# Reordering the engine schedules of the node and MLP phases, and moving the output base row add and store of the X3 phase to GpSimd and ScalarE

A Trainium2 kernel in raw Bass, reviewed for correctness before it was run.

## The reference

~~~python
import numpy as np
import jax
import jax.numpy as jnp
def _softmax(x, axis=-1):
    return jax.nn.softmax(x, axis=axis)
def _gelu(x):
    return jax.nn.gelu(x, approximate=True)
def _silu(x):
    return jax.nn.silu(x)
def _sigmoid(x):
    return jax.nn.sigmoid(x)
def _layernorm(x, axis=-1, eps=1e-05):
    m = jnp.mean(x, axis=axis, keepdims=True)
    v = jnp.var(x, axis=axis, keepdims=True)
    return (x - m) / jnp.sqrt(v + eps)
def _scatter_add(tgt, idx, src, axis=0):
    return tgt.at[idx].add(src)
def _segment_sum(src, seg, n):
    return jax.ops.segment_sum(src, seg, n)
kernel_name = 'mk_gnn_preln_d4_gnn_r32_350206'
def setup_inputs(seed: int=0):
    np.random.seed(seed)
    _w = jnp.asarray
    def _rec_inputs():
        import jax
        import jax.numpy as jnp
        _gk = jax.random.key(seed)
        x = -0.0003713 + 1 * jax.random.normal(jax.random.fold_in(_gk, 1), (50000, 128), jnp.float32)
        src = jax.random.randint(jax.random.fold_in(_gk, 2), (25000,), 0, 50000, jnp.int32)
        dst = jnp.minimum((50000 * jax.random.uniform(jax.random.fold_in(_gk, 3), (25000,)) ** 2.0).astype(jnp.int32), 49999)
        _o = jnp.argsort(dst, stable=True)
        src = src[_o]
        dst = dst[_o]
        edge_weight = jax.random.uniform(jax.random.fold_in(_gk, 12), (25000,), jnp.float32, 0.0, 0.999998)
        return (x, src, dst, edge_weight)
    x, src, dst, edge_weight = _rec_inputs()
    def _L0_gnn_setup():
        import jax, jax.numpy as jnp
        import numpy as np
        N_NODES = 3125
        IN_CH = 128
        HID_CH = 128
        N_EDGES = 50000
        key = jax.random.key(seed)
        k1, k2, k3, k4, k5 = jax.random.split(key, 5)
        x = jax.random.normal(k1, (N_NODES, IN_CH), dtype=jnp.float32)
        edge_index = jax.random.randint(k2, (2, N_EDGES), 0, N_NODES, dtype=jnp.int64)
        W = jax.random.normal(k3, (IN_CH, HID_CH), dtype=jnp.float32) / np.sqrt(IN_CH)
        b = jnp.zeros((HID_CH,), dtype=jnp.float32)
        prelu_a = jnp.full((HID_CH,), 0.25, dtype=jnp.float32)
        return {'x': x, 'edge_index': edge_index, 'W': W, 'b': b, 'prelu_a': prelu_a}
    _L0_gnn_all = _L0_gnn_setup()
    _L0_gnn_in = {k: v for k, v in _L0_gnn_all.items() if k in ('W', 'b', 'prelu_a')}
    del _L0_gnn_all
    def _L1_gnn_setup():
        import jax, jax.numpy as jnp
        import numpy as np
        N_NODES = 3125
        N_EDGES = 20000
        DIM = 128
        key = jax.random.key(seed)
        k1, k2, k3, k4, k5 = jax.random.split(key, 5)
        x = jax.random.normal(k1, (N_NODES, DIM), dtype=jnp.float32)
        edge_index = jax.random.randint(k2, (2, N_EDGES), 0, N_NODES, dtype=jnp.int64)
        edge_weight = jax.random.uniform(k3, (N_EDGES,), dtype=jnp.float32)
        W = jax.random.normal(k4, (DIM, DIM), dtype=jnp.float32) * (1.0 / np.sqrt(DIM))
        b = jax.random.normal(k5, (DIM,), dtype=jnp.float32) * 0.01
        return {'x': x, 'edge_index': edge_index, 'edge_weight': edge_weight, 'W': W, 'b': b}
    _L1_gnn_all = _L1_gnn_setup()
    _L1_gnn_in = {k: v for k, v in _L1_gnn_all.items() if k in ('W', 'b')}
    del _L1_gnn_all
    def _L2_gnn_setup():
        import jax, jax.numpy as jnp
        import numpy as np
        N, E, IN, OUT, H = (3125, 50000, 128, 128, 4)
        C = OUT // H
        NEG_SLOPE = 0.2
        BN_EPS = 1e-05
        key = jax.random.key(seed)
        k = jax.random.split(key, 6)
        x = jax.random.normal(k[0], (N, IN), dtype=jnp.float32)
        edge_index = jax.random.randint(k[1], (2, E), 0, N, dtype=jnp.int64)
        W = jax.random.normal(k[2], (IN, H * C), dtype=jnp.float32) / np.sqrt(IN)
        att_src = jax.random.normal(k[3], (H, C), dtype=jnp.float32) * 0.1
        att_dst = jax.random.normal(k[4], (H, C), dtype=jnp.float32) * 0.1
        gat_bias = jnp.zeros((H * C,), dtype=jnp.float32)
        bn_gamma = jnp.ones((OUT,), dtype=jnp.float32)
        bn_beta = jnp.zeros((OUT,), dtype=jnp.float32)
        return {'x': x, 'edge_index': edge_index, 'W': W, 'att_src': att_src, 'att_dst': att_dst, 'gat_bias': gat_bias, 'bn_gamma': bn_gamma, 'bn_beta': bn_beta}
    _L2_gnn_all = _L2_gnn_setup()
    _L2_gnn_in = {k: v for k, v in _L2_gnn_all.items() if k in ('W', 'att_src', 'att_dst', 'gat_bias', 'bn_gamma', 'bn_beta')}
    del _L2_gnn_all
    def _L3_gnn_setup():
        import jax, jax.numpy as jnp
        import numpy as np
        N_NODES = 50000
        N_EDGES = 18750
        N_IN = 128
        E_H = 256
        N_H = 256
        N_OUT = 128
        key = jax.random.key(seed)
        ks = jax.random.split(key, 8)
        x = jax.random.normal(ks[0], (N_NODES, N_IN), dtype=jnp.float32)
        edge_index = jax.random.randint(ks[1], (2, N_EDGES), 0, N_NODES, dtype=jnp.int64)
        s = lambda fan_in: 1.0 / np.sqrt(fan_in)
        W_e = jax.random.uniform(ks[2], (2 * N_IN, E_H), jnp.float32, -s(2 * N_IN), s(2 * N_IN))
        b_e = jnp.zeros((E_H,), jnp.float32)
        W_n1 = jax.random.uniform(ks[3], (E_H + N_IN, N_H), jnp.float32, -s(E_H + N_IN), s(E_H + N_IN))
        b_n1 = jnp.zeros((N_H,), jnp.float32)
        W_n2 = jax.random.uniform(ks[4], (N_H, N_OUT), jnp.float32, -s(N_H), s(N_H))
        b_n2 = jnp.zeros((N_OUT,), jnp.float32)
        return {'x': x, 'edge_index': edge_index, 'W_e': W_e, 'b_e': b_e, 'W_n1': W_n1, 'b_n1': b_n1, 'W_n2': W_n2, 'b_n2': b_n2}
    _L3_gnn_all = _L3_gnn_setup()
    _L3_gnn_in = {k: v for k, v in _L3_gnn_all.items() if k in ('W_e', 'b_e', 'W_n1', 'b_n1', 'W_n2', 'b_n2')}
    del _L3_gnn_all
    return {'x': x, 'src': src, 'dst': dst, 'edge_weight': edge_weight, 'L0_gnn_W': _L0_gnn_in['W'], 'L0_gnn_b': _L0_gnn_in['b'], 'L0_gnn_prelu_a': _L0_gnn_in['prelu_a'], 'L1_gnn_W': _L1_gnn_in['W'], 'L1_gnn_b': _L1_gnn_in['b'], 'L2_gnn_W': _L2_gnn_in['W'], 'L2_gnn_att_src': _L2_gnn_in['att_src'], 'L2_gnn_att_dst': _L2_gnn_in['att_dst'], 'L2_gnn_gat_bias': _L2_gnn_in['gat_bias'], 'L2_gnn_bn_gamma': _L2_gnn_in['bn_gamma'], 'L2_gnn_bn_beta': _L2_gnn_in['bn_beta'], 'L3_gnn_W_e': _L3_gnn_in['W_e'], 'L3_gnn_b_e': _L3_gnn_in['b_e'], 'L3_gnn_W_n1': _L3_gnn_in['W_n1'], 'L3_gnn_b_n1': _L3_gnn_in['b_n1'], 'L3_gnn_W_n2': _L3_gnn_in['W_n2'], 'L3_gnn_b_n2': _L3_gnn_in['b_n2']}
def reference(x, src, dst, edge_weight, L0_gnn_W, L0_gnn_b, L0_gnn_prelu_a, L1_gnn_W, L1_gnn_b, L2_gnn_W, L2_gnn_att_src, L2_gnn_att_dst, L2_gnn_gat_bias, L2_gnn_bn_gamma, L2_gnn_bn_beta, L3_gnn_W_e, L3_gnn_b_e, L3_gnn_W_n1, L3_gnn_b_n1, L3_gnn_W_n2, L3_gnn_b_n2):
    import jax
    import jax.numpy as jnp
    def _L0_gnn_ref(x, edge_index, W, b, prelu_a):
        import jax, jax.numpy as jnp
        import numpy as np
        N_NODES = 3125
        IN_CH = 128
        HID_CH = 128
        N_EDGES = 50000
        N = x.shape[0]
        loop = jnp.arange(N, dtype=edge_index.dtype)
        src = jnp.concatenate([edge_index[0], loop])
        dst = jnp.concatenate([edge_index[1], loop])
        deg = jax.ops.segment_sum(jnp.ones_like(dst, dtype=x.dtype), dst, num_segments=N)
        dinv = jnp.where(deg > 0, jax.lax.rsqrt(deg), 0.0)
        norm = dinv[src] * dinv[dst]
        xw = x @ W
        msgs = xw[src] * norm[:, None]
        agg = jax.ops.segment_sum(msgs, dst, num_segments=N) + b
        return jnp.where(agg >= 0, agg, prelu_a * agg)
    def _L1_gnn_ref(x, edge_index, edge_weight, W, b):
        import jax, jax.numpy as jnp
        import numpy as np
        N_NODES = 3125
        N_EDGES = 20000
        DIM = 128
        row, col = (edge_index[0], edge_index[1])
        msgs = edge_weight[:, None] * x[row]
        agg = jax.ops.segment_sum(msgs, col, num_segments=x.shape[0])
        return agg @ W.T + b
    def _L2_gnn_ref(x, edge_index, W, att_src, att_dst, gat_bias, bn_gamma, bn_beta):
        import jax, jax.numpy as jnp
        import numpy as np
        N, E, IN, OUT, H = (3125, 50000, 128, 128, 4)
        C = OUT // H
        NEG_SLOPE = 0.2
        BN_EPS = 1e-05
        n = x.shape[0]
        h = (x @ W).reshape(n, H, C)
        loop = jnp.arange(n, dtype=edge_index.dtype)
        src = jnp.concatenate([edge_index[0], loop])
        dst = jnp.concatenate([edge_index[1], loop])
        a_src = jnp.einsum('nhc,hc->nh', h, att_src)
        a_dst = jnp.einsum('nhc,hc->nh', h, att_dst)
        e = jax.nn.leaky_relu(a_src[src] + a_dst[dst], NEG_SLOPE)
        m = jax.ops.segment_max(e, dst, num_segments=n)
        e = jnp.exp(e - m[dst])
        s = jax.ops.segment_sum(e, dst, num_segments=n)
        alpha = e / (s[dst] + 1e-16)
        msg = h[src] * alpha[:, :, None]
        out = jax.ops.segment_sum(msg, dst, num_segments=n).reshape(n, H * C)
        out = out + gat_bias
        mean = jnp.mean(out, axis=0)
        var = jnp.var(out, axis=0)
        out = bn_gamma * (out - mean) * jax.lax.rsqrt(var + BN_EPS) + bn_beta
        return jax.nn.relu(out + x)
    def _L3_gnn_ref(x, edge_index, W_e, b_e, W_n1, b_n1, W_n2, b_n2):
        import jax, jax.numpy as jnp
        import numpy as np
        N_NODES = 50000
        N_EDGES = 18750
        N_IN = 128
        E_H = 256
        N_H = 256
        N_OUT = 128
        src, dest = (edge_index[0], edge_index[1])
        edge_in = jnp.concatenate([x[src], x[dest]], axis=1)
        edge_attr = jax.nn.relu(edge_in @ W_e + b_e)
        msg = jax.nn.relu(jnp.concatenate([x[dest], edge_attr], axis=1) @ W_n1 + b_n1)
        agg = jax.ops.segment_sum(msg, dest, num_segments=x.shape[0])
        return jax.nn.relu(agg @ W_n2 + b_n2)
    edge_index = jnp.stack([src, dst])
    h = jnp.maximum(_layernorm(x, axis=-1), 0.0)
    x = x + _L0_gnn_ref(h, edge_index, L0_gnn_W, L0_gnn_b, L0_gnn_prelu_a)
    h = jnp.maximum(_layernorm(x, axis=-1), 0.0)
    x = x + _L1_gnn_ref(h, edge_index, edge_weight, L1_gnn_W, L1_gnn_b)
    h = jnp.maximum(_layernorm(x, axis=-1), 0.0)
    x = x + _L2_gnn_ref(h, edge_index, L2_gnn_W, L2_gnn_att_src, L2_gnn_att_dst, L2_gnn_gat_bias, L2_gnn_bn_gamma, L2_gnn_bn_beta)
    h = jnp.maximum(_layernorm(x, axis=-1), 0.0)
    x = x + _L3_gnn_ref(h, edge_index, L3_gnn_W_e, L3_gnn_b_e, L3_gnn_W_n1, L3_gnn_b_n1, L3_gnn_W_n2, L3_gnn_b_n2)
    return x
_drawn_inputs = setup_inputs
def setup_inputs(seed=0):
    import zlib
    import numpy as np
    out = dict(_drawn_inputs(seed))
    spreads = {'L0_gnn_b': (0.0, 0.1),
     'L0_gnn_prelu_a': (0.25, 0.6),
     'L2_gnn_gat_bias': (0.0, 0.8),
     'L2_gnn_bn_gamma': (1.0, 0.2),
     'L2_gnn_bn_beta': (0.0, 0.1),
     'L3_gnn_b_e': (0.0, 0.8),
     'L3_gnn_b_n1': (0.0, 0.567),
     'L3_gnn_b_n2': (0.0, 0.1)}
    factors = {'L1_gnn_b': 7.639, 'L2_gnn_att_dst': 7.491, 'L3_gnn_W_e': 3.762}
    for name, (base, spread) in spreads.items():
        noise = np.random.default_rng([zlib.crc32(name.encode()), seed]).standard_normal(out[name].shape)
        drawn = base * np.exp(spread * noise) if base else spread * noise
        out[name] = jnp.asarray(drawn.astype(out[name].dtype))
    for name, factor in factors.items():
        out[name] = (out[name] * factor).astype(out[name].dtype)
    return out
~~~

## The kernel before

This version passed the check below.

Parts that the change does not touch are left out, as marked.

~~~python
import concourse.bass as bass
from concourse import mybir
from contextlib import ExitStack
F32 = mybir.dt.float32
I32 = mybir.dt.int32
ALU = mybir.AluOpType
ACT = mybir.ActivationFunctionType
AX = mybir.AxisListType
N, D = 50000, 128
E = 25000
H, C = 4, 32
HS = C + 1
GW = H * HS + H
EH = 256
EPT = 125
RW = EPT + 1
NT = E // EPT
HT = NT // 2
GT = 4
NGE = NT // GT
SLOTS = NT * RW
ROWS = N + SLOTS
NF = N // 128
MAIN = 128 * NF
TAIL = N - MAIN
GD = 3
NGD = NF // GD
EPS = 1e-5
BIG = float(1 << 20)
LOW = -1e30
# ... lines 31 to 53 left out
class Mem:
# ... lines 55 to 57 left out
    def sb(self, name, shape, dt=F32):
        return self.ctx.enter_context(self.nc.sbuf_tensor(f"{self.tag}_{name}", shape, dt))
    def ps(self, name, shape):
        return self.ctx.enter_context(self.nc.psum_tensor(f"{self.tag}_ps_{name}", shape, F32))
    def sem(self, name):
        s = self.ctx.enter_context(self.nc.semaphore(f"{self.tag}_{name}"))
# ... lines 64 to 128 left out
def phase_prep(nc, m, kp, T, a):
# ... lines 130 to 141 left out
    RT = sb("RT", [128, NF + 1, 2])
# ... lines 143 to 202 left out
    def _(sp):
# ... lines 204 to 208 left out
        sp.dma_start(Ei[1:HT, 0, 0:1], dst2[0:HT - 1, EPT - 1:EPT], allow_slow_non_contiguous=True).then_inc(s_ld, 16)
        sp.dma_start(Ei[:, 1, 0:1], dst2[HT - 1:NT - 1, EPT - 1:EPT], allow_slow_non_contiguous=True).then_inc(s_ld, 16)
        sp.dma_start(Ei[:, 0, RW:RW + 1], dst2[1:HT + 1, 0:1], allow_slow_non_contiguous=True).then_inc(s_ld, 16)
        sp.dma_start(Ei[0:HT - 1, 1, RW:RW + 1], dst2[HT + 1:NT, 0:1], allow_slow_non_contiguous=True).then_inc(s_ld, 16)
        sp.dma_start(kp.w0[:, :], a["L0_gnn_W"]).then_inc(s_w, 16)
        sp.dma_start(w1[:, :], a["L1_gnn_W"]).then_inc(s_w, 16)
# ... lines 215 to 334 left out
def phase_nodes(nc, m, kp, T, a):
    sb, sem = m.sb, m.sem
    X = [sb(f"x{i}", [128, GD, 128]) for i in range(4)]
# ... lines 338 to 343 left out
    Z = [[sb(f"z{w}{i}", [128, GD, 128]) for i in range(2)] for w in range(2)]
# ... lines 345 to 348 left out
    G = [sb(f"g{i}", [128, GD, GW]) for i in range(2)]
# ... lines 350 to 359 left out
    s_ic, s_sc, s_gt, s_rc = sem("idx_copied"), kp.s_scattered, kp.s_gathered, sem("redir_copied")
    def cut(t, g):
        p, n = node_size(g)
        return t[0:p, 0:n, :]
    def pst(b, g, w=128):
        p, n = node_size(g)
        return b[0:p, 0:n * w].rearrange("p (n w) -> p n w", n=n)
# ... lines 367 to 376 left out
    def _(sp):
        def load(g):
# ... lines 379 to 382 left out
            s = g % 4 if known(g) else slot[0]
            sp.dma_start(cut(X[s], g), node_view(a["x"], 128, g)).then_inc(s_x[s], 16)
        slot = [0]
        load(0)
        load(1)
        def body(t, u):
# ... lines 389 to 391 left out
            if there(g, groups):
                sp.wait_ge(s_x1, g + 1)
                sp.dma_start(node_view(T["X1"], 128, g), cut(X1[s], g)).then_inc(s_s1[s], 16)
                sp.wait_ge(s_x2, g + 1)
                sp.dma_start(node_view(T["X2"], 128, g), cut(X2[s], g)).then_inc(s_s2[s], 16)
            g, s = t - 3, (u - 3) % 4
            if there(g, groups):
                sp.wait_ge(s_ge, g + 1)
                sp.dma_start(node_view(T["G"], GW, g), cut(G[s % 2], g)).then_inc(s_sg[s % 2], 16)
        steps(sp, groups, 4, 2, body)
        for s in range(4):
# ... lines 403 to 408 left out
    def _(dve):
# ... lines 410 to 418 left out
        def norm(g, w, x, u):
            p, n = node_size(g)
            dve.wait_ge(s_sd[w], g + 1)
            dve.reciprocal(rs[w][u][0:p, 0:n], sd[w][u][0:p, 0:n]).then_inc(s_rs[w], 1)
            if not before(g, 2):
                dve.wait_ge(s_t[w], g - 1)
            dve.wait_ge(s_rs[w], g + 1)
            for q in range(n):
                ins = dve.tensor_scalar(Z[w][u % 2][0:p, q, :], x[0:p, q, :], mv[w][u][0:p, q, 0:1],
                                        rs[w][u][0:p, q:q + 1], ALU.subtract, ALU.mult)
            ins.then_inc(s_z[w], 1)
        def body(t, u):
            g = t
# ... lines 432 to 446 left out
            if there(g, groups):
                p, n = node_size(g)
                dve.wait_ge(s_b, g + 1)
                if not before(g, 4):
                    dve.wait_ge(s_s1[s], landed(g - 4, s, 4))
                dve.tensor_tensor(cut(X1[s], g), cut(X[s], g), pst(bank[3], g), ALU.add).then_inc(s_x1, 1)
                if not before(g, 4):
                    dve.wait_ge(s_s2[s], landed(g - 4, s, 4))
                dve.wait_ge(s_x1, g + 1)
                dve.tensor_tensor(cut(X2[s], g), cut(X1[s], g), kp.b1[0:p, 0:n, :], ALU.add).then_inc(s_x2, 1)
                dve.wait_ge(s_x2, g + 1)
                stats(g, 1, X2[s], s)
        steps(dve, groups, 4, 2, body)
    @block.scalar
    def _(act):
        def root(g, w, s):
            p, n = node_size(g)
            act.wait_ge(s_mv[w], g + 1)
            act.activation(sd[w][s][0:p, 0:n], mv[w][s][0:p, 0:n, 1], ACT.Sqrt, bias=kp.eps[0:p, 0:1]).then_inc(s_sd[w], 1)
        def relu(g, w, s):
            act.wait_ge(s_t[w], g + 1)
# ... lines 468 to 470 left out
            elif not before(g, 2):
                act.wait_ge(s_g, g - 1)
            act.activation(feat(HTr[w][s % 2], g), featps(bank[4 * w + s % 2], g), ACT.Relu).then_inc(s_h[w], 1)
        def body(t, u):
            if there(t, groups):
# ... lines 476 to 481 left out
            if there(g2, groups):
                act.wait_ge(s_g, g2 + 1)
                if not before(g2, 2):
                    act.wait_ge(s_sg[s2 % 2], landed(g2 - 2, s2 % 2, 2))
                act.activation(cut(G[s2 % 2], g2), pst(bank[6 + s2 % 2], g2, GW), ACT.Copy).then_inc(s_ge, 1)
            if there(t, groups):
                act.wait_ge(s_y, t + 1)
                if not before(t, 2):
                    act.wait_ge(s_p, t - 1)
                act.activation(feat(Rp[u % 2], t), featps(bank[2], t), ACT.Relu, bias=kp.b0[:, 0:1])
                act.activation(feat(Qp[u % 2], t), featps(bank[2], t), ACT.Relu, bias=kp.nb0[:, 0:1], scale=-1.0).then_inc(s_q, 1)
            g1, s1 = t - 1, (u - 1) % 4
            if there(g1, groups):
                root(g1, 1, s1)
        steps(act, groups, 4, 2, body)
    @block.tensor
    def _(pe):
        def turn(g, w, s):
            p, n = node_size(g)
            pe.wait_ge(s_z[w], g + 1)
            if not before(g, 2):
                pe.wait_ge(s_h[w], g - 1)
            o = featps(bank[4 * w + s % 2], g)
            for q in range(n):
                ins = pe.transpose(o[:, q, :], Z[w][s % 2][0:p, q, :], kp.ident[0:p, 0:p])
            ins.then_inc(s_t[w], 1)
        def body(t, u):
            g, s = t - 2, (u - 2) % 4
            if there(g, groups):
                p, n = node_size(g)
                turn(g, 1, s)
                pe.wait_ge(s_h[1], g + 1)
                if not before(g, 2):
                    pe.wait_ge(s_ge, g - 1)
                o = pst(bank[6 + s % 2], g, GW)
                for q in range(n):
                    ins = pe.matmul(o[:, q, :], HTr[1][s % 2][:, q, 0:p], kp.wg[:, :], start=True, stop=True)
                ins.then_inc(s_g, 1)
            g, s = t - 1, (u - 1) % 4
            if there(g, groups):
                p, n = node_size(g)
                pe.wait_ge(s_p, g + 1)
                if not before(g, 1):
                    pe.wait_ge(s_x1, g)
                o = pst(bank[3], g)
                for q in range(n):
                    ins = pe.transpose(o[:, q, :], Pt[s % 2][:, q, 0:p], kp.ident[:, :])
                ins.then_inc(s_b, 1)
            if there(t, groups):
                turn(t, 0, u)
                pe.wait_ge(s_h[0], t + 1)
                if not before(t, 1):
                    pe.wait_ge(s_q, t)
                pe.matmul(featps(bank[2], t), kp.w0[:, :], feat(HTr[0][u % 2], t), start=True, stop=True).then_inc(s_y, 1)
        steps(pe, groups, 4, 2, body)
    @block.gpsimd
    def _(pool):
        def scatter(t, u):
            r = u % 2
            if not there(t, NGE):
                return
            if not before(t, 2):
                gate(kp, pool, s_sc[r], landed(t - 2, r, 2, GT))
# ... lines 545 to 583 left out
def phase_edges0(nc, m, kp, T, a):
# ... lines 585 to 596 left out
    M = [sb(f"m{i}", [RW, GT, 128]) for i in range(2)]
    S = [sb(f"s{i}", [RW, GT, RW]) for i in range(2)]
    Hd = [sb(f"hd{i}", [RW, GT, 128]) for i in range(2)]
    AT = [sb(f"at{i}", [128, GT, RW]) for i in range(2)]
# ... lines 601 to 631 left out
    def _(dve):
# ... lines 633 to 645 left out
        def body(t, u):
# ... lines 647 to 654 left out
            if there(t, NGE):
# ... lines 656 to 667 left out
                for q in range(GT):
                    ins = dve.tensor_scalar(M[r][:, q, :], Xs[u][:, q, :], mv[r][:, q, 0:1], 0.0, ALU.subtract, ALU.max)
                ins.then_inc(s_m, 1)
                dve.wait_ge(s_sd, t + 1)
                dve.reciprocal(rs[r][:, :], sd[r][:, :]).then_inc(s_rs, 1)
                dve.wait_ge(s_rs, t + 1)
                cols = bass.ds(t * GT, GT)
                dve.tensor_tensor(hs[r][:, :], rs[r][:, GT:2 * GT], kp.dinv2[:, cols], ALU.mult).then_inc(s_h, 1)
                dve.tensor_tensor(scl[r][:, :], rs[r][:, 0:GT], kp.dd[:, cols], ALU.mult).then_inc(s_sc0, 1)
                dve.wait_ge(s_sc0, t + 1)
                dve.memset(scl[r][0:1, :], 1.0).then_inc(s_sc, 1)
                dve.wait_ge(s_h, t + 1)
                dve.scalar_tensor_tensor(hb[r][:, :], mv[r][:, GT:2 * GT, 0], -1.0, hs[r][:, :], ALU.mult, ALU.mult).then_inc(s_hn, 1)
                dve.wait_ge(s_sc, t + 1)
                for q in range(GT):
# ... lines 683 to 693 left out
    def _(act):
        def body(t, u):
# ... lines 696 to 698 left out
            act.wait_ge(s_mv, t + 1)
            act.activation(sd[r][:, :], mv[r][:, :, 1], ACT.Sqrt, bias=kp.eps[0:RW, 0:1]).then_inc(s_sd, 1)
            act.wait_ge(s_hn, t + 1)
            for q in range(GT):
                ins = act.activation(Hd[r][:, q, :], Xd[u][:, q, :], ACT.Relu, bias=hb[r][:, q:q + 1], scale=hs[r][:, q:q + 1])
            ins.then_inc(s_hd, 1)
            act.wait_ge(s_m, t + 1)
            for q in range(GT):
                if before(t, 1) and q == 0:
# ... lines 708 to 713 left out
            act.activation(AT[r][:, :, :], psA[r][:, 0:GT * RW].rearrange("p (q e) -> p q e", q=GT), ACT.Copy).then_inc(s_at, 1)
            act.wait_ge(s_z, t + 1)
            z = psZ[r][:, 0:GT * RW].rearrange("p (q e) -> p q e", q=GT)
            if not before(t, 2):
                act.wait_ge(s_p, t - 1)
            act.activation(Rp[r][:, :, :], z, ACT.Relu, bias=kp.b0[:, 0:1])
            act.activation(Qp[r][:, :, :], z, ACT.Relu, bias=kp.nb0[:, 0:1], scale=-1.0).then_inc(s_q, 1)
        steps(act, NGE, 1, 0, body)
    @block.tensor
    def _(pe):
        def body(t, u):
            r = u % 2
            if there(t, NGE):
                pe.wait_ge(s_s, t + 1)
                pe.wait_ge(s_hd, t + 1)
                for q in range(GT):
                    pe.wait_ge(s_ci, t * GT + q + 1)
                    o = 128 * (q % 2)
                    pe.matmul(psC[0:1, o:o + 128], S[r][:, q, 0:1], M[r][:, q, :], start=True, stop=True).then_inc(s_co, 1)
                    ag = psA[r][:, q * RW:(q + 1) * RW]
                    pe.matmul(ag, M[r][:, q, :], S[r][:, q, :], start=True, stop=False)
# ... lines 735 to 739 left out
                pe.matmul(psZ[r][:, 0:GT * RW].rearrange("p (q e) -> p q e", q=GT), kp.w0[:, :], AT[r][:, :, :],
                          start=True, stop=True).then_inc(s_z, 1)
            g, r = t - 1, (u - 1) % 2
            if there(g, NGE):
# ... lines 744 to 750 left out
def phase_edges1(nc, m, kp, T, a):
# ... lines 752 to 760 left out
    M = [sb(f"m{i}", [RW, GT, 128]) for i in range(2)]
    S = [sb(f"s{i}", [RW, GT, RW]) for i in range(2)]
    AT = [sb(f"at{i}", [128, GT, RW]) for i in range(2)]
    X2 = [sb(f"x2{i}", [RW, GT, 128]) for i in range(4)]
    Z = [sb(f"z{i}", [RW, GT, 128]) for i in range(2)]
    HT2 = [sb(f"ht{i}", [128, GT, RW]) for i in range(2)]
    G = [sb(f"g{i}", [RW, GT, GW]) for i in range(4)]
# ... lines 768 to 783 left out
    def _(sp):
# ... lines 785 to 789 left out
        def body(t, u):
            load(t, u)
            g, s = t - 3, (u - 3) % 4
            if there(g, NGE):
                sp.wait_ge(s_x2, g + 1)
                sp.dma_start(state_rows(T["X2"])[:, bass.ds(g * GT, GT), :], X2[s][:, :, :]).then_inc(s_s2[s], 16)
                sp.wait_ge(s_ge, g + 1)
                sp.dma_start(state_rows(T["G"])[:, bass.ds(g * GT, GT), :], G[s][:, :, :]).then_inc(s_sg[s], 16)
        steps(sp, NGE, 4, 0, body)
# ... lines 799 to 950 left out
def phase_attend(nc, m, kp, T, a):
# ... lines 952 to 958 left out
    S = [sb(f"s{i}", [RW, GT, RW]) for i in range(2)]
# ... lines 960 to 963 left out
    MF = [sb(f"mf{i}", [H, W4]) for i in range(2)]
    MB = [sb(f"mb{i}", [H, W4]) for i in range(2)]
# ... lines 966 to 969 left out
    M = [sb(f"m{i}", [RW, GT, H, HS]) for i in range(2)]
    U = sb("u", [RW, GT, H, C])
    V = sb("v", [RW, GT, H, C])
    den = sb("den", [RW, GT, H])
    rec = sb("rec", [RW, GT, H])
    O = [sb(f"o{i}", [RW, GT, 128]) for i in range(4)]
    SQ = [sb(f"sq{i}", [RW, GT, 128]) for i in range(2)]
# ... lines 977 to 1037 left out
    def _(dve):
# ... lines 1039 to 1049 left out
        def body(t, u):
# ... lines 1051 to 1086 left out
            if there(g, NGE):
# ... lines 1088 to 1114 left out
                dve.wait_ge(s_re, g + 1)
                dve.reciprocal(rec[:, :, :], den[:, :, :]).then_inc(s_fr, 1)
                if not before(g, 4):
                    dve.wait_ge(s_os[s], landed(g - 4, s, 4))
# ... lines 1119 to 1150 left out
            if there(g, NGE):
# ... lines 1152 to 1162 left out
                for q in range(GT):
                    ins = dve.tensor_tensor(M[re][:, q, :, :], Gs[s][:, q, 0:H * HS].rearrange("p (h c) -> p h c", h=H),
                                            p0[:, q, :].unsqueeze(2).to_broadcast([RW, H, HS]), ALU.mult)
                ins.then_inc(s_m, 1)
                dve.wait_ge(s_m, g + 1)
                for q in range(GT):
                    if before(g, 1) and q == 0:
# ... lines 1170 to 1197 left out
    def _(pe):
        pe.wait_ge(s_sa, 32)
        def body(t, u):
# ... lines 1201 to 1227 left out
            if there(g, NGE):
# ... lines 1229 to 1231 left out
                for q in range(GT):
                    pe.wait_ge(s_ci, g * GT + q + 1)
                    o = ocol(rg, q)
                    pe.matmul(psO[rg][0:RW, o:o + H * HS].rearrange("p (h c) -> p h c", h=H), S[rg][:, q, :], M[rg][:, q, :, :],
                              start=True, stop=True).then_inc(s_co, 1)
            g, s = t - 4, u
            if there(g, NGE):
# ... lines 1239 to 1246 left out
def phase_stats(nc, m, kp, T, a):
    sb, sem = m.sb, m.sem
    G = [sb(f"g{i}", [128, GD, GW]) for i in range(4)]
    SQ = [sb(f"sq{i}", [128, GD, 128]) for i in range(4)]
    GC = [sb(f"gc{i}", [128, GD, 128]) for i in range(4)]
    RT = sb("rt", [128, NF + 1, 2])
# ... lines 1253 to 1259 left out
    def _(sp):
        sp.dma_start(RT[:, 0:NF, :], T["R"][0:MAIN, :].rearrange("(p r) c -> p r c", p=128)).then_inc(s_rt, 16)
        sp.dma_start(RT[0:TAIL, NF, :], T["R"][MAIN:N, :]).then_inc(s_rt, 16)
        def body(t, u):
            if there(t, groups):
# ... lines 1265 to 1267 left out
                p, n = node_size(t)
                sp.dma_start(G[u][0:p, 0:n, :], node_view(T["G"], GW, t)).then_inc(s_g[u], 16)
        steps(sp, groups, 1, 0, body)
    def heads(g, u):
# ... lines 1272 to 1277 left out
    def _(dve):
# ... lines 1279 to 1281 left out
        def body(t, u):
            if there(t, groups):
                dve.wait_ge(s_g[u], landed(t, u, 4))
                if not before(t, 4):
                    dve.wait_ge(s_n, t - 3)
# ... lines 1287 to 1293 left out
    def _(act):
        def body(t, u):
            if there(t, groups):
                act.wait_ge(s_g[u], landed(t, u, 4))
                if not before(t, 4):
                    act.wait_ge(s_n, t - 3)
# ... lines 1300 to 1316 left out
def phase_x3(nc, m, kp, T, a, out):
# ... lines 1318 to 1333 left out
    Z = [sb(f"z{i}", [128, GT, 128]) for i in range(2)]
    HTb = [sb(f"ht{i}", [128, GD, 128]) for i in range(2)]
    V = [sb(f"v{i}", [128, GT, 128]) for i in range(2)]
    X3 = [sb(f"x3{i}", [128, GT, 128]) for i in range(4)]
    OU = [sb(f"ou{i}", [128, GD, 128]) for i in range(4)]
# ... lines 1339 to 1352 left out
    block = m.ctx.enter_context(nc.Block())
    def cut(t, g):
        p, n = node_size(g)
        return t[0:p, 0:n, :]
# ... lines 1357 to 1361 left out
    def _(sp):
# ... lines 1363 to 1365 left out
            sp.dma_start(b2[:, q, :], a["L3_gnn_b_n2"].partition_broadcast(128)).then_inc(s_ld, 16)
        def load(g, s):
            if there(g, groups):
                if not before(g, 4):
                    sp.wait_ge(s_x3, g - 3)
                sp.dma_start(cut(X2[s], g), node_view(T["X2"], 128, g)).then_inc(s_x[s], 16)
        def body(t, u):
            load(t, u)
            g, s = t - 3, (u - 3) % 4
            if there(g, groups):
                sp.wait_ge(s_x3, g + 1)
                sp.dma_start(node_view(T["X3"], 128, g), cut(X3[s], g)).then_inc(s_s3[s], 16)
                sp.wait_ge(s_out, g + 1)
                sp.dma_start(node_view(out, 128, g), cut(OU[s], g)).then_inc(s_so[s], 16)
        steps(sp, groups, 4, 0, body)
        def ebody(t, u):
            if there(t, NGE):
                if known(t) and t < 4:
                    sp.wait_ge(s_x3, groups)
                if not before(t, 4):
                    sp.wait_ge(e_x3, t - 3)
                sp.dma_start(X2[u][0:RW, :, :], erows("X2", t)).then_inc(e_x[u], 16)
                sp.dma_start(O2[u][0:RW, :, :], erow2("O2", t)).then_inc(e_o[u], 16)
            g, s = t - 2, (u - 2) % 4
            if there(g, NGE):
                sp.wait_ge(e_x3, g + 1)
                sp.dma_start(erows("X3", g), X3[s][0:RW, :, :]).then_inc(e_s3[s], 16)
        steps(sp, NGE, 3, 0, ebody)
        for s in range(4):
            sp.wait_ge(s_s3[s], 16 * len(range(s, groups, 4)))
            sp.wait_ge(s_so[s], 16 * len(range(s, groups, 4)))
            sp.wait_ge(e_s3[s], 16 * len(range(s, NGE, 4)))
        sp.wait_ge(s_bx, 64)
        last = T["X3"][N:ROWS, :].rearrange("(k p) d -> k p d", p=RW)[:, RW - 1, :]
        for b in range(2):
            sp.dma_start(last[b * HT:(b + 1) * HT, :], Bx[:, b, :]).then_inc(s_bxs, 16)
        sp.wait_ge(s_bxs, 32)
    @block.gpsimd
    def _(pool):
        for s in range(4):
            pool.wait_ge(e_s3[s], 16 * len(range(s, NGE, 4)))
        for b in range(2):
            pool.indirect_dma_start(Bx[:, b, :], None, T["X3"],
                                    bass.IndirectOffsetOnAxis(ap=kp.bslot[:, b:b + 1], axis=0)).then_inc(s_bx, 16)
    @block.vector
    def _(dve):
        n = [0]
        def done(ins):
            n[0] += 1
            ins.then_inc(s_c, 1)
            dve.wait_ge(s_c, n[0])
        def v(i, w=1):
            return vec[:, i:i + w]
# ... lines 1419 to 1436 left out
        dve.tensor_scalar(r2[:, :, :], b2[:, :, :], 0.0, None, ALU.max)
        done(dve.tensor_tensor(wg2[:, :].rearrange("p (h c) -> p h c", h=H),
                               kp.wg[:, 0:H * HS].rearrange("p (h c) -> p h c", h=H)[:, :, 0:C],
                               psV[:, 0:128].rearrange("p (h c) -> p h c", h=H), ALU.mult))
        done(dve.tensor_tensor(wd[:, :], wg2[:, :], kp.ident[:, :], ALU.add))
        def body(t, u):
            g, s, r = t - 2, (u - 2) % 4, u % 2
            if there(g, groups):
                p, nn = node_size(g)
                dve.wait_ge(s_o, g + 1)
                if not before(g, 4):
                    dve.wait_ge(s_s3[s], landed(g - 4, s, 4))
                    dve.wait_ge(s_so[s], landed(g - 4, s, 4))
                dve.scalar_tensor_tensor(cut(X3[s], g), psO[r][0:p, 0:nn * 128].rearrange("p (n d) -> p n d", n=nn), 0.0,
                                         cut(X2[s], g), ALU.max, ALU.add).then_inc(s_x3, 1)
            if there(t, groups):
                p, nn = node_size(t)
                dve.wait_ge(s_x[u], landed(t, u, 4))
                for q in range(nn):
                    ins = dve.bn_stats(st[r][0:p, q, :], X2[u][0:p, q, :])
                ins.then_inc(s_st, 1)
                gate(kp, dve, s_st, t + 1)
                for q in range(nn):
                    ins = dve.bn_aggr(mv[r][0:p, q, :], st[r][0:p, q, :])
                ins.then_inc(s_mv, 1)
            if there(g, groups):
                p, nn = node_size(g)
                dve.wait_ge(s_x3, g + 1)
                dve.tensor_tensor(cut(OU[s], g), cut(X3[s], g), r2[0:p, 0:nn, :], ALU.add).then_inc(s_out, 1)
            if there(t, groups):
                p, nn = node_size(t)
                dve.wait_ge(s_sd, t + 1)
                dve.reciprocal(rs[r][0:p, 0:nn], sd[r][0:p, 0:nn]).then_inc(s_rs, 1)
                if not before(t, 2):
                    dve.wait_ge(s_t, t - 1)
                dve.wait_ge(s_rs, t + 1)
                for q in range(nn):
                    ins = dve.tensor_scalar(Z[r][0:p, q, :], X2[u][0:p, q, :], mv[r][0:p, q, 0:1], rs[r][0:p, q:q + 1],
                                            ALU.subtract, ALU.mult)
                ins.then_inc(s_z, 1)
        steps(dve, groups, 3, 0, body)
        def ebody(t, u):
            r = u % 2
            if there(t, NGE):
# ... lines 1481 to 1494 left out
                dve.wait_ge(e_sd, t + 1)
                dve.reciprocal(rs[r][0:RW, :], sd[r][0:RW, :]).then_inc(e_rs, 1)
                dve.wait_ge(e_rs, t + 1)
                for q in range(GT):
                    ins = dve.tensor_scalar(Z[r][0:RW, q, :], X2[u][0:RW, q, :], mv[r][0:RW, q, 0:1], rs[r][0:RW, q:q + 1],
                                            ALU.subtract, ALU.mult)
                ins.then_inc(e_z, 1)
                dve.wait_ge(e_z, t + 1)
                dve.wait_ge(e_v1, t + 1)
                dve.scalar_tensor_tensor(V[r][0:RW, :, :], Z[r][0:RW, :, :], 0.0, V[r][0:RW, :, :], ALU.max, ALU.add).then_inc(e_v2, 1)
                if known(t) and t < 4:
                    dve.wait_ge(s_s3[u], 16 * len(range(u, groups, 4)))
                if not before(t, 4):
                    dve.wait_ge(e_s3[u], landed(t - 4, u, 4))
                dve.wait_ge(e_v2, t + 1)
                dve.scalar_tensor_tensor(X3[u][0:RW, :, :], V[r][0:RW, :, :], 0.0, X2[u][0:RW, :, :], ALU.max, ALU.add).then_inc(e_x3, 1)
        steps(dve, NGE, 1, 0, ebody)
    @block.scalar
    def _(act):
        act.wait_ge(s_c, 4)
        act.activation(vec[:, 4:5], vec[:, 3:4], ACT.Sqrt, bias=kp.eps[:, 0:1]).then_inc(s_sq, 1)
        def body(t, u):
            r = u % 2
            if there(t, groups):
                p, n = node_size(t)
                act.wait_ge(s_mv, t + 1)
                act.activation(sd[r][0:p, 0:n], mv[r][0:p, 0:n, 1], ACT.Sqrt, bias=kp.eps[0:p, 0:1]).then_inc(s_sd, 1)
                act.wait_ge(s_t, t + 1)
                if not before(t, 2):
                    act.wait_ge(s_o, t - 1)
                act.activation(HTb[r][:, 0:n, 0:p], psT[r][:, 0:n * p].rearrange("f (n p) -> f n p", n=n), ACT.Relu).then_inc(s_h, 1)
        steps(act, groups, 1, 0, body)
        def ebody(t, u):
            r = u % 2
            if there(t, NGE):
                act.wait_ge(e_mv, t + 1)
                act.activation(sd[r][0:RW, :], mv[r][0:RW, :, 1], ACT.Sqrt, bias=kp.eps[0:RW, 0:1]).then_inc(e_sd, 1)
        steps(act, NGE, 1, 0, ebody)
    @block.tensor
    def _(pe):
        pe.wait_ge(s_c, 10)
        pe.matmul(psV[:, 0:256], kp.ones[:, :], ds[:, :, :].rearrange("p a d -> p (a d)"), start=True, stop=True).then_inc(s_bc, 1)
        pe.wait_ge(s_c, 12)
        def body(t, u):
            r = u % 2
            if there(t, groups):
                p, n = node_size(t)
                pe.wait_ge(s_z, t + 1)
                if not before(t, 2):
                    pe.wait_ge(s_h, t - 1)
                for q in range(n):
                    ins = pe.transpose(psT[r][:, q * p:(q + 1) * p], Z[r][0:p, q, :], kp.ident[0:p, 0:p])
                ins.then_inc(s_t, 1)
                pe.wait_ge(s_h, t + 1)
                if not before(t, 2):
                    pe.wait_ge(s_x3, t - 1)
                for q in range(n):
                    o = psO[r][0:p, q * 128:(q + 1) * 128]
# ... lines 1553 to 1556 left out
def phase_mlp(nc, m, kp, T, a, out):
# ... lines 1558 to 1567 left out
    Z = [sb(f"z{i}", [RW, 2 * GT, 128]) for i in range(2)]
    Fx = [sb(f"fx{i}", [RW, GT, RW]) for i in range(2)]
    S = [sb(f"s{i}", [RW, GT, RW]) for i in range(2)]
# ... lines 1571 to 1573 left out
    Y = [sb(f"y{i}", [RW, GT, 128]) for i in range(2)]
    V = [sb(f"v{i}", [RW, GT, 128]) for i in range(2)]
    OU = [sb(f"ou{i}", [RW, GT, 128]) for i in range(4)]
# ... lines 1577 to 1595 left out
    def _(sp):
# ... lines 1597 to 1599 left out
        for h in range(2):
            sp.dma_start(be[:, h:h + 1], a["L3_gnn_b_e"][h * 128:(h + 1) * 128].rearrange("(p a) -> p a", a=1)).then_inc(s_w, 16)
            sp.dma_start(bn1[:, h:h + 1], a["L3_gnn_b_n1"][h * 128:(h + 1) * 128].rearrange("(p a) -> p a", a=1)).then_inc(s_w, 16)
        for q in range(GT):
            sp.dma_start(b2[:, q, :], a["L3_gnn_b_n2"].partition_broadcast(128)).then_inc(s_w, 16)
        def body(t, u):
            if there(t, NGE):
                if not before(t, 4):
                    sp.wait_ge(s_o, t - 3)
                sp.dma_start(Xd[u][:, :, :], state_rows(T["X3"])[:, bass.ds(t * GT, GT), :]).then_inc(s_xd[u], 16)
        steps(sp, NGE, 1, 0, body)
    @block.gpsimd
# ... lines 1612 to 1631 left out
    def _(dve):
# ... lines 1633 to 1640 left out
        def body(t, u):
            indices(t + 2, (u + 2) % 4)
            r = u % 2
            if there(t, NGE):
# ... lines 1645 to 1649 left out
                ins.then_inc(s_st, 1)
                gate(kp, dve, s_st, t + 1)
                for q in range(2 * GT):
                    ins = dve.bn_aggr(mv[r][:, q, :], st[r][:, q, :])
                ins.then_inc(s_mv, 1)
                if not before(t, 2):
                    dve.wait_ge(s_t, t - 1)
                for q in range(GT):
                    k = t * GT + q
                    ins = dve.tensor_scalar(Fx[r][:, q, :], tile_row(kp, k), kp.dcol[:, bass.ds(k, 1)],
                                            kp.tlastc[:, bass.ds(k, 1)], ALU.is_equal, ALU.mult)
                ins.then_inc(s_fx, 1)
                dve.wait_ge(s_sd, t + 1)
                dve.reciprocal(rs[r][:, :], sd[r][:, :]).then_inc(s_rs, 1)
                dve.wait_ge(s_rs, t + 1)
                for w, x in enumerate((Xs[u], Xd[u])):
                    for q in range(GT):
                        i = w * GT + q
                        ins = dve.tensor_scalar(Z[r][:, i, :], x[:, q, :], mv[r][:, i, 0:1], rs[r][:, i:i + 1], ALU.subtract, ALU.mult)
                ins.then_inc(s_z, 1)
            g, r1 = t - 1, (u - 1) % 2
            if there(g, NGE):
                if not before(g, 2):
                    dve.wait_ge(s_co, (g - 1) * GT)
                for q in range(GT):
                    k = g * GT + q
                    ins = dve.tensor_scalar(S[r1][:, q, :], tile_row(kp, k), kp.dcol[:, bass.ds(k, 1)], None, ALU.is_equal)
                ins.then_inc(s_s, 1)
            g, s = t - 3, (u - 3) % 4
            if there(g, NGE):
                r3 = s % 2
                dve.wait_ge(s_co, (g + 1) * GT)
                if there(g + 1, NGE):
                    dve.wait_ge(s_ci, (g + 1) * GT + 1)
                dve.tensor_tensor(V[r3][:, :, :], psR[0:RW, :].rearrange("p (q d) -> p q d", q=GT), b2[0:RW, :, :], ALU.add).then_inc(s_v, 1)
                if not before(g, 4):
                    dve.wait_ge(s_sc[s], landed(g - 4, s, 4, GT) + scattered[s])
                dve.tensor_copy(iro[s][:, :], kp.sidx[:, bass.ds(g * GT, GT)]).then_inc(s_io, 1)
                dve.wait_ge(s_v, g + 1)
                dve.scalar_tensor_tensor(OU[s][:, :, :], V[r3][:, :, :], 0.0, Xd[s][:, :, :], ALU.max, ALU.add).then_inc(s_o, 1)
        steps(dve, NGE, 4, 2, body)
    @block.scalar
    def _(act):
        act.wait_ge(s_w, 16 * (7 + GT))
        def body(t, u):
            r = u % 2
            g1, r1 = t - 1, (u - 1) % 2
            g2, r2 = t - 2, (u - 2) % 2
            if there(t, NGE):
                act.wait_ge(s_mv, t + 1)
                act.activation(sd[r][:, :], mv[r][:, :, 1], ACT.Sqrt, bias=kp.eps[0:RW, 0:1]).then_inc(s_sd, 1)
            for h in range(2):
                if there(g1, NGE):
                    act.wait_ge(s_e, 2 * g1 + h + 1)
                    act.activation(Eb[r1][:, h, :], psE[h][:, 0:W4], ACT.Relu, bias=be[:, h:h + 1]).then_inc(s_er, 1)
                carry(g2, r2, h)
            if there(t, NGE):
                act.wait_ge(s_t, t + 1)
                if not before(t, 2):
                    act.wait_ge(s_m, 2 * (t - 1))
                for w in range(2):
                    ins = act.activation(Hb[r][:, w, :], psH[w][:, 0:W4], ACT.Relu)
                ins.then_inc(s_h, 1)
            carry(g2, r2, 2)
            if there(g1, NGE):
                act.wait_ge(s_m, 2 * g1 + 1)
                act.activation(Mb[r1][:, 0, :], psM[0][:, 0:W4], ACT.Relu, bias=bn1[:, 0:1]).then_inc(s_mr, 1)
            carry(g2, r2, 3)
            if there(g1, NGE):
                act.wait_ge(s_m, 2 * g1 + 2)
                act.activation(Mb[r1][:, 1, :], psM[1][:, 0:W4], ACT.Relu, bias=bn1[:, 1:2]).then_inc(s_mr, 1)
                act.wait_ge(s_y, g1 + 1)
                act.activation(Y[r1][:, :, :], psY[0:RW, :].rearrange("p (q d) -> p q d", q=GT), ACT.Copy).then_inc(s_ye, 1)
        def carry(g, r, q):
            if not there(g, NGE):
                return
            if q == 0:
                act.wait_ge(s_ye, g + 1)
            if before(g, 1) and q == 0:
                act.activation(Y[r][0:1, q, :], kp.zrow[0:1, 0:128], ACT.Copy).then_inc(s_ci, 1)
                return
            act.wait_ge(s_co, g * GT + q)
            o = 128 * ((q + GT - 1) % GT)
# ... lines 1733 to 1735 left out
    def _(pe):
        pe.wait_ge(s_w, 16 * (7 + GT))
        def body(t, u):
# ... lines 1739 to 1741 left out
            def sums(q):
                if not there(g2, NGE):
                    return
                if q == 0:
                    pe.wait_ge(s_s, g2 + 1)
                    if not before(g2, 1):
                        pe.wait_ge(s_v, g2)
                pe.wait_ge(s_ci, g2 * GT + q + 1)
                pe.matmul(psR[0:RW, q * 128:(q + 1) * 128], S[r2][:, q, :], Y[r2][:, q, :], start=True, stop=True).then_inc(s_co, 1)
            if there(g1, NGE):
                for h in range(2):
                    if h == 0:
                        pe.wait_ge(s_h, g1 + 1)
                    if not before(g1, 1):
                        pe.wait_ge(s_er, 2 * (g1 - 1) + h + 1)
                    for w in range(2):
                        ins = pe.matmul(psE[h][:, 0:W4], we[:, w, h * 128:(h + 1) * 128], Hb[r1][:, w, :], start=(w == 0), stop=(w == 1))
# ... lines 1759 to 1763 left out
            if there(t, NGE):
                pe.wait_ge(s_z, t + 1)
                pe.wait_ge(s_fx, t + 1)
                if not before(t, 1):
                    pe.wait_ge(s_h, t)
                for q in range(GT):
                    pe.transpose(psH[0][:, q * RW:(q + 1) * RW], Z[r][:, q, :], kp.ident[0:RW, 0:RW])
# ... lines 1771 to 1773 left out
            if there(g1, NGE):
                for h in range(2):
                    if not before(g1, 1):
                        pe.wait_ge(s_mr, 2 * (g1 - 1) + h + 1)
                    if h == 0:
                        pe.wait_ge(s_er, 2 * g1 + 2)
                    for w in range(3):
                        x = Hb[r1][:, 1, :] if w == 0 else Eb[r1][:, w - 1, :]
                        ins = pe.matmul(psM[h][:, 0:W4], wn1[:, w, h * 128:(h + 1) * 128], x, start=(w == 0), stop=(w == 2))
                    ins.then_inc(s_m, 1)
                    if h == 0:
                        sums(3)
                pe.wait_ge(s_mr, 2 * g1 + 2)
                if not before(g1, 1):
                    pe.wait_ge(s_ye, g1)
                for q in range(GT):
                    for w in range(2):
# ... lines 1791 to 1796 left out
INPUTS = ["x", "src", "dst", "edge_weight", "L0_gnn_W", "L0_gnn_b", "L0_gnn_prelu_a", "L1_gnn_W", "L1_gnn_b",
          "L2_gnn_W", "L2_gnn_att_src", "L2_gnn_att_dst", "L2_gnn_gat_bias", "L2_gnn_bn_gamma", "L2_gnn_bn_beta",
          "L3_gnn_W_e", "L3_gnn_b_e", "L3_gnn_W_n1", "L3_gnn_b_n1", "L3_gnn_W_n2", "L3_gnn_b_n2"]
def gnn_kernel(nc, a, out, phases=99):
    T = {name: nc.dram_tensor(f"t_{name}", shape, F32, kind="Internal").ap() for name, shape in (
# ... lines 1802 to 1815 left out
PHASES = [phase_prep, phase_nodes, phase_edges0, phase_edges1, phase_attend, phase_stats, phase_x3, phase_mlp]
WITH_OUT = [phase_x3, phase_mlp]
def kernel(**inputs):
# ... lines 1819 to 1823 left out
    for name in INPUTS:
        x = _np.ascontiguousarray(inputs[name])
        arrays[f"in_{name}_dram"] = x
        a[name] = nc.dram_tensor(f"in_{name}_dram", x.shape, mybir.dt.from_np(x.dtype), kind="ExternalInput").ap()
    out = nc.dram_tensor("out_0_dram", (N, D), F32, kind="ExternalOutput").ap()
# ... lines 1829 to 1831 left out
~~~

## The change

The change shortens the busiest in-order queues. In the node phase, TensorE issues the second transpose, the back-transpose and the first transpose before the G matmuls, so ScalarE's ReLU is covered by other work. In the X3 phase, the `OU = X3 + r2` add moves from VectorE to GpSimd and the store of `out` moves from the sync queue to ScalarE's queue, with `s_out` and `s_so` guarding the slots. In the MLP phase, VectorE normalises at the end of its trip and ScalarE runs each carry copy one step earlier, so the serial carry chain begins sooner.

~~~diff
--- before.py
+++ after.py
@@ -505,19 +505,11 @@
             for q in range(n):
                 ins = pe.transpose(o[:, q, :], Z[w][s % 2][0:p, q, :], kp.ident[0:p, 0:p])
             ins.then_inc(s_t[w], 1)
         def body(t, u):
-            g, s = t - 2, (u - 2) % 4
-            if there(g, groups):
-                p, n = node_size(g)
-                turn(g, 1, s)
-                pe.wait_ge(s_h[1], g + 1)
-                if not before(g, 2):
-                    pe.wait_ge(s_ge, g - 1)
-                o = pst(bank[6 + s % 2], g, GW)
-                for q in range(n):
-                    ins = pe.matmul(o[:, q, :], HTr[1][s % 2][:, q, 0:p], kp.wg[:, :], start=True, stop=True)
-                ins.then_inc(s_g, 1)
+            g2, s2 = t - 2, (u - 2) % 4
+            if there(g2, groups):
+                turn(g2, 1, s2)
             g, s = t - 1, (u - 1) % 4
             if there(g, groups):
                 p, n = node_size(g)
                 pe.wait_ge(s_p, g + 1)
@@ -528,8 +520,18 @@
                     ins = pe.transpose(o[:, q, :], Pt[s % 2][:, q, 0:p], kp.ident[:, :])
                 ins.then_inc(s_b, 1)
             if there(t, groups):
                 turn(t, 0, u)
+            if there(g2, groups):
+                p, n = node_size(g2)
+                pe.wait_ge(s_h[1], g2 + 1)
+                if not before(g2, 2):
+                    pe.wait_ge(s_ge, g2 - 1)
+                o = pst(bank[6 + s2 % 2], g2, GW)
+                for q in range(n):
+                    ins = pe.matmul(o[:, q, :], HTr[1][s2 % 2][:, q, 0:p], kp.wg[:, :], start=True, stop=True)
+                ins.then_inc(s_g, 1)
+            if there(t, groups):
                 pe.wait_ge(s_h[0], t + 1)
                 if not before(t, 1):
                     pe.wait_ge(s_q, t)
                 pe.matmul(featps(bank[2], t), kp.w0[:, :], feat(HTr[0][u % 2], t), start=True, stop=True).then_inc(s_y, 1)
@@ -1374,10 +1376,8 @@
             g, s = t - 3, (u - 3) % 4
             if there(g, groups):
                 sp.wait_ge(s_x3, g + 1)
                 sp.dma_start(node_view(T["X3"], 128, g), cut(X3[s], g)).then_inc(s_s3[s], 16)
-                sp.wait_ge(s_out, g + 1)
-                sp.dma_start(node_view(out, 128, g), cut(OU[s], g)).then_inc(s_so[s], 16)
         steps(sp, groups, 4, 0, body)
         def ebody(t, u):
             if there(t, NGE):
                 if known(t) and t < 4:
@@ -1401,8 +1401,17 @@
             sp.dma_start(last[b * HT:(b + 1) * HT, :], Bx[:, b, :]).then_inc(s_bxs, 16)
         sp.wait_ge(s_bxs, 32)
     @block.gpsimd
     def _(pool):
+        pool.wait_ge(s_c, 12)
+        def body(t, u):
+            if there(t, groups):
+                p, nn = node_size(t)
+                pool.wait_ge(s_x3, t + 1)
+                if not before(t, 4):
+                    pool.wait_ge(s_so[u], landed(t - 4, u, 4))
+                pool.tensor_tensor(cut(OU[u], t), cut(X3[u], t), r2[0:p, 0:nn, :], ALU.add).then_inc(s_out, 1)
+        steps(pool, groups, 1, 0, body)
         for s in range(4):
             pool.wait_ge(e_s3[s], 16 * len(range(s, NGE, 4)))
         for b in range(2):
             pool.indirect_dma_start(Bx[:, b, :], None, T["X3"],
@@ -1445,9 +1454,9 @@
                 p, nn = node_size(g)
                 dve.wait_ge(s_o, g + 1)
                 if not before(g, 4):
                     dve.wait_ge(s_s3[s], landed(g - 4, s, 4))
-                    dve.wait_ge(s_so[s], landed(g - 4, s, 4))
+                    dve.wait_ge(s_out, g - 3)
                 dve.scalar_tensor_tensor(cut(X3[s], g), psO[r][0:p, 0:nn * 128].rearrange("p (n d) -> p n d", n=nn), 0.0,
                                          cut(X2[s], g), ALU.max, ALU.add).then_inc(s_x3, 1)
             if there(t, groups):
                 p, nn = node_size(t)
@@ -1458,12 +1467,8 @@
                 gate(kp, dve, s_st, t + 1)
                 for q in range(nn):
                     ins = dve.bn_aggr(mv[r][0:p, q, :], st[r][0:p, q, :])
                 ins.then_inc(s_mv, 1)
-            if there(g, groups):
-                p, nn = node_size(g)
-                dve.wait_ge(s_x3, g + 1)
-                dve.tensor_tensor(cut(OU[s], g), cut(X3[s], g), r2[0:p, 0:nn, :], ALU.add).then_inc(s_out, 1)
             if there(t, groups):
                 p, nn = node_size(t)
                 dve.wait_ge(s_sd, t + 1)
                 dve.reciprocal(rs[r][0:p, 0:nn], sd[r][0:p, 0:nn]).then_inc(s_rs, 1)
@@ -1503,8 +1508,9 @@
                 dve.wait_ge(e_v1, t + 1)
                 dve.scalar_tensor_tensor(V[r][0:RW, :, :], Z[r][0:RW, :, :], 0.0, V[r][0:RW, :, :], ALU.max, ALU.add).then_inc(e_v2, 1)
                 if known(t) and t < 4:
                     dve.wait_ge(s_s3[u], 16 * len(range(u, groups, 4)))
+                    dve.wait_ge(s_out, groups)
                 if not before(t, 4):
                     dve.wait_ge(e_s3[u], landed(t - 4, u, 4))
                 dve.wait_ge(e_v2, t + 1)
                 dve.scalar_tensor_tensor(X3[u][0:RW, :, :], V[r][0:RW, :, :], 0.0, X2[u][0:RW, :, :], ALU.max, ALU.add).then_inc(e_x3, 1)
@@ -1522,9 +1528,13 @@
                 act.wait_ge(s_t, t + 1)
                 if not before(t, 2):
                     act.wait_ge(s_o, t - 1)
                 act.activation(HTb[r][:, 0:n, 0:p], psT[r][:, 0:n * p].rearrange("f (n p) -> f n p", n=n), ACT.Relu).then_inc(s_h, 1)
-        steps(act, groups, 1, 0, body)
+            g, s = t - 3, (u - 3) % 4
+            if there(g, groups):
+                act.wait_ge(s_out, g + 1)
+                act.dma_start(node_view(out, 128, g), cut(OU[s], g)).then_inc(s_so[s], 16)
+        steps(act, groups, 4, 0, body)
         def ebody(t, u):
             r = u % 2
             if there(t, NGE):
                 act.wait_ge(e_mv, t + 1)
@@ -1658,16 +1668,8 @@
                     k = t * GT + q
                     ins = dve.tensor_scalar(Fx[r][:, q, :], tile_row(kp, k), kp.dcol[:, bass.ds(k, 1)],
                                             kp.tlastc[:, bass.ds(k, 1)], ALU.is_equal, ALU.mult)
                 ins.then_inc(s_fx, 1)
-                dve.wait_ge(s_sd, t + 1)
-                dve.reciprocal(rs[r][:, :], sd[r][:, :]).then_inc(s_rs, 1)
-                dve.wait_ge(s_rs, t + 1)
-                for w, x in enumerate((Xs[u], Xd[u])):
-                    for q in range(GT):
-                        i = w * GT + q
-                        ins = dve.tensor_scalar(Z[r][:, i, :], x[:, q, :], mv[r][:, i, 0:1], rs[r][:, i:i + 1], ALU.subtract, ALU.mult)
-                ins.then_inc(s_z, 1)
             g, r1 = t - 1, (u - 1) % 2
             if there(g, NGE):
                 if not before(g, 2):
                     dve.wait_ge(s_co, (g - 1) * GT)
@@ -1686,39 +1688,46 @@
                     dve.wait_ge(s_sc[s], landed(g - 4, s, 4, GT) + scattered[s])
                 dve.tensor_copy(iro[s][:, :], kp.sidx[:, bass.ds(g * GT, GT)]).then_inc(s_io, 1)
                 dve.wait_ge(s_v, g + 1)
                 dve.scalar_tensor_tensor(OU[s][:, :, :], V[r3][:, :, :], 0.0, Xd[s][:, :, :], ALU.max, ALU.add).then_inc(s_o, 1)
+            if there(t, NGE):
+                dve.wait_ge(s_sd, t + 1)
+                dve.reciprocal(rs[r][:, :], sd[r][:, :]).then_inc(s_rs, 1)
+                dve.wait_ge(s_rs, t + 1)
+                for w, x in enumerate((Xs[u], Xd[u])):
+                    for q in range(GT):
+                        i = w * GT + q
+                        ins = dve.tensor_scalar(Z[r][:, i, :], x[:, q, :], mv[r][:, i, 0:1], rs[r][:, i:i + 1], ALU.subtract, ALU.mult)
+                ins.then_inc(s_z, 1)
         steps(dve, NGE, 4, 2, body)
     @block.scalar
     def _(act):
         act.wait_ge(s_w, 16 * (7 + GT))
         def body(t, u):
             r = u % 2
             g1, r1 = t - 1, (u - 1) % 2
             g2, r2 = t - 2, (u - 2) % 2
+            carry(g2, r2, 0)
             if there(t, NGE):
                 act.wait_ge(s_mv, t + 1)
                 act.activation(sd[r][:, :], mv[r][:, :, 1], ACT.Sqrt, bias=kp.eps[0:RW, 0:1]).then_inc(s_sd, 1)
             for h in range(2):
                 if there(g1, NGE):
                     act.wait_ge(s_e, 2 * g1 + h + 1)
                     act.activation(Eb[r1][:, h, :], psE[h][:, 0:W4], ACT.Relu, bias=be[:, h:h + 1]).then_inc(s_er, 1)
-                carry(g2, r2, h)
+                carry(g2, r2, h + 1)
             if there(t, NGE):
                 act.wait_ge(s_t, t + 1)
                 if not before(t, 2):
                     act.wait_ge(s_m, 2 * (t - 1))
                 for w in range(2):
                     ins = act.activation(Hb[r][:, w, :], psH[w][:, 0:W4], ACT.Relu)
                 ins.then_inc(s_h, 1)
-            carry(g2, r2, 2)
-            if there(g1, NGE):
-                act.wait_ge(s_m, 2 * g1 + 1)
-                act.activation(Mb[r1][:, 0, :], psM[0][:, 0:W4], ACT.Relu, bias=bn1[:, 0:1]).then_inc(s_mr, 1)
             carry(g2, r2, 3)
             if there(g1, NGE):
-                act.wait_ge(s_m, 2 * g1 + 2)
-                act.activation(Mb[r1][:, 1, :], psM[1][:, 0:W4], ACT.Relu, bias=bn1[:, 1:2]).then_inc(s_mr, 1)
+                for h in range(2):
+                    act.wait_ge(s_m, 2 * g1 + h + 1)
+                    act.activation(Mb[r1][:, h, :], psM[h][:, 0:W4], ACT.Relu, bias=bn1[:, h:h + 1]).then_inc(s_mr, 1)
                 act.wait_ge(s_y, g1 + 1)
                 act.activation(Y[r1][:, :, :], psY[0:RW, :].rearrange("p (q d) -> p q d", q=GT), ACT.Copy).then_inc(s_ye, 1)
         def carry(g, r, q):
             if not there(g, NGE):
~~~

## The check

The check is the build for the chip, then a run in the instruction-level simulator with its race detector on. The run must end, and the outputs must be finite and agree with the reference within bounds. The ways it can end:

A. it passes
B. a data race: two accesses to the same memory (SBUF, PSUM or DRAM) that nothing orders, a PSUM bank conflict among them
C. a semaphore race: a wait that different increments can meet, or an increment or clear that is not ordered with a wait and can change what the wait sees
D. deadlock or hang: instructions wait on each other for ever, whether the build finds the cycle, the simulator stops, or the run times out
E. NaN or inf turns up in an output or on the way
F. wrong values: finite, but they differ from the reference by more than the check allows
G. a read of memory that was never written or still holds another tile's data, or an access out of bounds
H. the build refuses the kernel: no space, an operand or instruction that the hardware rules do not allow, or a check of the builder such as low-precision accumulation
I. the chip stops the program with an error

## The review, before the run

Riskiest first: X3 slot handoff, MLP ordering, node-phase ordering.

**X3 phase: X3 and OU slots**
- X3[s] is written by VectorE and read by the SP store and now by GpSimd. The rewrite for g waits for `s_s3[s]` and `dve.wait_ge(s_out, g - 3)`. The count g-3 means adds 0..g-4 are complete, which is exactly the slot's last reader.
- OU[u] is written by GpSimd after `s_so[u] >= landed(t - 4, u, 4)`. ScalarE stores it after `s_out >= g + 1`. Store g+4 cannot issue until store g has landed, so two DMAs never share `s_so[s]` in flight.
- r2 is written by a VectorE instruction without an increment. Two later VectorE instructions carry the `done` increments, and `pool.wait_ge(s_c, 12)` is the same count PE uses before it reads `wd`. In-order completion covers r2, as it already does for `Rp` ahead of `Qp`.
- Edge loop: it rewrites X3[0..3], and `dve.wait_ge(s_out, groups)` is added beside the `s_s3` wait on the first four trips.
- Trips: ScalarE has lag 3 and now uses `steps(act, groups, 4, 0, body)`, as SP does. GpSimd uses `1, 0`, which the edge loop also uses with `before(t, 4)`. All stores issue, and SP still waits for the full `s_so` totals before the phase ends.
- Cycle check: X3(g) needs add g-4, which needs store g-8, issued in ScalarE trip g-5. ScalarE trip t needs add t-3, which needs X3(t-3) from VectorE trip t-1. There is no cycle.
- The dropped `dve.wait_ge(s_x3, g + 1)` only guarded the removed VectorE add. `st`, `mv` and `rs` still have the `s_st`, `s_sd` and `s_rs` waits.
- GpSimd touches only SBUF here, so the Trainium skill's PSUM page (GpSimd cannot reach PSUM) is respected.

**MLP phase**
- The ScalarE order is now carry0, sqrt, E0, carry1, E1, carry2, H, carry3, M0, M1, Y. The visible parts and the old ScalarE waits imply a PE order of E0, sums0, E1, sums1, transposes, sums2, M0, sums3, M1, Y. Each carry q needs sums q-1, and each sums q needs carry q. Both orders can be merged.
- carry0 for t-2 needs `s_ye >= t-1` and sums3 of t-3, both from trip t-1. It therefore cannot wait on anything of trip t.
- VectorE: Z(t) now follows S(t-1), V(t-3) and OU(t-3). V(t-3) needs `s_co >= (t-2)*4` and carry0(t-2), so it needs ScalarE and PE trip t-1, which need at most Z(t-1). That is done in the previous VectorE trip.
- sums0(t-2) needs V(t-3) through `s_v`, which precedes Z(t). PE transposes for t come after sums1. There is no cycle.
- `psR`: ScalarE's carry, PE's sums and VectorE's V remain serialised by `s_co`, `s_ci` and `s_v`.
- `Y[r]`: the row-0 write follows `s_ye`, and the full rewrite follows sums3 of the slot's previous user.
- `Hb`, `Eb`, `Mb`, `sd`: their waits are unchanged. sqrt(t) follows `s_mv`, which comes after reciprocal(t-2) in VectorE order.
- `r` and `u` are not rebound before the moved Z block, and `carry` is defined before `steps` runs.
- At trips 50 and 51 (NGE = 50) the carries run without some or all of their neighbours, and the order still agrees.

**Node phase**
- `turn(g2, 1)` still precedes its ReLU. G waits `s_h[1] >= g2 + 1` and `s_ge >= g2 - 1`.
- `HTr[1]` reuse waits on `s_g`, so delaying G is guarded.
- The back-transpose of t-1 needs `s_p`, which comes from the previous trip's Rp and Qp. G is still issued before `s_y`, in the order ScalarE needs.
- Bank 6/7 reuse is unchanged, and 3 × 136 = 408 columns fit one bank.

Arithmetic and shapes are unchanged. The least trusted place is the MLP carry ring, because the GpSimd gather's release wait and part of PE's body are not shown. A gather into a four-slot `Xs` would have to wait on something other than Z or a later event to break.

A 87%, B 4%, C 2%, D 4%, E 0.5%, F 1%, G 0.5%, H 1%, I 0%.
Forecast: A

## The result

The version passed the check.

## Which parts matter

Each of these was run through the same check:

- the change without its part at lines 509 to 532 (from `g, s = t - 2, (u - 2) % 4`) of the kernel before: passed the check
- the change without its part at lines 1378 to 1405 (from `sp.wait_ge(s_out, g + 1)`) of the kernel before: deadlocked ("DeadlockException: Deadlock detected! / simulate(): machine quiescent with 8 timeline(s) still parked — deadlock: /   core 0 I-11111: parked on SemWait { wait: SyncWait { sync_type: semaphore, id: 132, ant_name: Some("x3_out"), wait_mode: sem_ge_imm, wait_value: Some(1), wait_reg: None }, receive_overhead_ns: 0 }")
- the change without its part at lines 1662 to 1690 (from `dve.wait_ge(s_sd, t + 1)`) of the kernel before: passed the check

## Why

The X3 phase carries the most risk, because the readers and writers of two slot rings moved to other engines.

**X3 ring.** VectorE writes `X3[s]`. The sync queue's store and GpSimd's add read it. Before group g rewrites the slot, VectorE waits for `s_s3[s]` and for `dve.wait_ge(s_out, g - 3)`. A count of g-3 means adds 0 to g-4 are complete, and add g-4 is the slot's previous GpSimd reader. The same order also holds through ScalarE, which waits for `s_out` at g-3 in its trip g-1, ahead of the ReLU of group g on which the matmul and the X3 write of group g depend. The edge loop reuses the same four tiles, and `dve.wait_ge(s_out, groups)` covers that handover in its first four trips.

**OU ring.** GpSimd waits for `pool.wait_ge(s_so[u], landed(t - 4, u, 4))` before it refills a slot. ScalarE waits for `act.wait_ge(s_out, g + 1)` before it stores it. The sync queue still waits for every `s_so[s]` total near the end of its phase X3 code, so moving the store did not drop that wait.

**r2.** The instruction that writes `r2` has no increment, but two counted VectorE instructions follow it. `pool.wait_ge(s_c, 12)` uses the count that TensorE already waits for before its main loop.

**The part that decides.** The part at lines 1378 to 1405 holds both the removal of the old store and GpSimd's add. Without it, VectorE's own add is still gone, so nothing increments `s_out`. The sync queue in trip 3 issues load 3, waits for `s_x3`, stores X3 and then waits for `s_out` at 1. ScalarE in trip 3 waits for the same value after its ReLU. Neither wait has a producer anywhere. VectorE then lacks load 4, which the sync queue would issue in its trip 4, so VectorE stops in trip 4 and does not reach its own `s_out` wait at group 4. The message, a wait on `x3_out` for value 1, fits this. It does not name the engine.

**MLP phase.** Z of tile t now follows V of tile t-3. V waits for all sums of tile t-3 and for carry 0 of tile t-2. That carry is now ScalarE's first step of trip t. It needs `s_ye` at t-1, which Y supplied in ScalarE's previous trip, and sums 3 of tile t-3 from TensorE's previous trip. Nothing there needs Z of tile t. A carry 0 placed after ScalarE's `s_t` wait for tile t would close a cycle: V waits for the carry, the carry for the transposes, the transposes for Z, and Z stands behind V (not run). Leaving VectorE's old order in place also passed, so the new ScalarE order works with either placement of Z.

**Node phase.** The G matmuls still wait for `s_h[1]` at g2+1 and `s_ge` at g2-1. They still precede the matmul that increments `s_y`, and ScalarE drains G before it waits for `s_y`. The old TensorE order also passed, so both orders agree with the other engines.

**Not settled.** No run removes a single guard wait, so the need for each rests on reading. The old ScalarE order with the moved Z block was not run. The two passing runs show that those moves are not needed for correctness. No timing is shown.

## On a chip

A pass does not show that the new schedule is faster. The Trainium skill's SBUF page says that of a VectorE instruction in a 2-port mode and a GpSimd instruction, the one that starts first holds the shared port pair for its whole length and the other blocks, and the fp32 `tensor_scalar` that writes `Z` can meet those conditions while GpSimd now runs its add. Nothing shown measures that on a chip.

## The review in hindsight

The forecast was right. The main step was the slot accounting in the X3 phase: "The count g-3 means adds 0..g-4 are complete, which is exactly the slot's last reader", together with the OU chain through `s_out` and `s_so` and the added edge-loop wait. The run that deadlocked fits the producer that the review placed on GpSimd.

One step was loose. The review wrote that V of tile t-3 "needs ScalarE and PE trip t-1", although carry 0 of tile t-2 is issued in ScalarE trip t. The conclusion stands because that carry is the first step of its trip and depends only on earlier trips, which the review said in the line on carry0.

## What to carry to other kernels

When an operation moves to another engine, list every slot it reads or writes, then check the rewrite wait of each slot against the new reader's semaphore, including the next loop that reuses the tiles. Check that each semaphore keeps a producer: a removed add whose replacement is missing leaves an engine parked on its semaphore, as the deadlocked run shows. When work moves later in an in-order queue, follow each wait it now stands behind and confirm that none of them needs that work.
